# A change to a kernel

A Trainium2 kernel in Tile for eight cores. Each change is traced through the code before it is run; then its result is given, and at the end why.

## The inputs

From the reference program:

~~~python
kernel_name = 'mk_seq_postln_d1_jaxref_r8_3d908b'
~~~

The reference program's inputs, by name, type and shape, before any split over the cores:

~~~text
L0_attn_x: bfloat16 [4, 1024, 128]
L0_attn_ln_w: bfloat16 [128]
L0_attn_ln_b: bfloat16 [128]
L0_attn_W_in: bfloat16 [128, 512]
L0_attn_conv_w: bfloat16 [256, 1, 4]
L0_attn_conv_b: bfloat16 [256]
L0_attn_W_xproj: bfloat16 [256, 136]
L0_attn_W_dt: bfloat16 [8, 256]
L0_attn_b_dt: bfloat16 [256]
L0_attn_A_log: bfloat16 [256, 64]
L0_attn_D: bfloat16 [256]
L0_attn_W_out: bfloat16 [256, 128]
L0_ffn_router_w: bfloat16 [4, 128, 4]
L0_ffn_router_b: bfloat16 [4, 4]
L0_ffn_ln_g: bfloat16 [4, 4, 128]
L0_ffn_ln_b: bfloat16 [4, 4, 128]
L0_ffn_w1: bfloat16 [4, 4, 128, 512]
L0_ffn_b1: bfloat16 [4, 4, 512]
L0_ffn_w2: bfloat16 [4, 4, 512, 128]
L0_ffn_b2: bfloat16 [4, 4, 128]
~~~

## The kernel

This version passes the check below. Lines that stand in the diff are not repeated here, as marked.

~~~python
from contextlib import ExitStack
import concourse.bass as bass
import concourse.tile as tile
from concourse import mybir
from concourse.replica_groups import get_cc_xor_peer_info
DT = mybir.dt
F32, BF = DT.float32, DT.bfloat16
ALU = mybir.AluOpType
AF = mybir.ActivationFunctionType
AX = mybir.AxisListType
PSUM = bass.MemoryType.PSUM
T = 1024
NW = 34
TP = 1056
EPS = 1e-5
P8 = ("core_a", "core_b")
L0 = "L0_attn_"
LF = "L0_ffn_"
def input_shard_spec():
    return {
        L0 + "x": (P8, None, None),
        L0 + "W_dt": (None, "hbm"),
        L0 + "b_dt": ("hbm",),
        L0 + "A_log": ("hbm", None),
        L0 + "D": ("hbm",),
        L0 + "W_out": ("hbm", None),
    }
def _bc(ap, dim, n):
    a = [list(d) for d in ap.ap]
    a.insert(dim, [0, n])
# ... lines 31 to 47 stand in the diff
    i = {k[len(L0):] if k.startswith(L0) else k[len(LF):]: v for k, v in ins.items() if k.startswith(L0)}
    f = {k[len(LF):]: v for k, v in ins.items() if k.startswith(LF)}
    V, S, G, PE, SY = nc.vector, nc.scalar, nc.gpsimd, nc.tensor, nc.sync
    with ExitStack() as es:
        cst = es.enter_context(tc.tile_pool(name="cst", bufs=1))
        big = es.enter_context(tc.tile_pool(name="big", bufs=1))
        wk = es.enter_context(tc.tile_pool(name="wk", bufs=2))
        pid = nc.partition_id()
        h = pid % 2
        man = ExitStack()
        man.enter_context(tc.manual_schedule(engines={mybir.EngineType.PE, mybir.EngineType.Activation,
                                                      mybir.EngineType.DVE, mybir.EngineType.Pool}))
        x_sb = big.tile([128, 8, 128], BF, name="x_sb")
        xv = i["x"][0].rearrange("(t p) m -> p t m", p=128)
        wxi = big.tile([128, 2, 128], BF, name="wxi")
        wz = big.tile([128, 128], BF, name="wz")
        cw = big.tile([128, 2, 512], BF, name="cw")
        wx = big.tile([128, 2, 136], BF, name="wx")
        wdt = cst.tile([8, 128], BF, name="wdt")
        pp = cst.tile([128, 6], BF, name="pp")
        wout = big.tile([128, 128], BF, name="wout")
        alog = big.tile([128, 64], BF, name="alog")
        Win = i["W_in"]
        cwf = i["conv_w"].rearrange("d o k -> o (d k)")
        def col(eng, k, src):
            eng.dma_start(out=pp[:, k : k + 1], in_=src.rearrange("(d o) -> d o", o=1))
        offs = [h * 128, (1 - h) * 128]
        NL = "natural_log_exp_and_others"
        S.preload_act_table_set(NL)
        SY.dma_start(out=x_sb[:, 0:2], in_=xv[:, 0:2])
        SY.dma_start(out=cw[:, 0, :], in_=cwf[:, bass.ds(offs[0] * 4, 512)].broadcast_to([128, 512]))
        SY.dma_start(out=wxi[:, 0, :], in_=Win[:, bass.ds(offs[0], 128)])
        col(S, 0, i["ln_w"])
        col(S, 1, i["ln_b"])
        SY.dma_start(out=cw[:, 1, :], in_=cwf[:, bass.ds(offs[1] * 4, 512)].broadcast_to([128, 512]))
        SY.dma_start(out=wxi[:, 1, :], in_=Win[:, bass.ds(offs[1], 128)])
        col(SY, 4, i["conv_b"][bass.ds(offs[0], 128)])
        SY.dma_start(out=alog[:], in_=i["A_log"][:, :])
        col(SY, 5, i["conv_b"][bass.ds(offs[1], 128)])
        SY.dma_start(out=wx[:, 0, :], in_=i["W_xproj"][bass.ds(offs[0], 128), :])
        SY.dma_start(out=wx[:, 1, :], in_=i["W_xproj"][bass.ds(offs[1], 128), :])
        SY.dma_start(out=wdt[:], in_=i["W_dt"][:, :])
        col(SY, 2, i["b_dt"])
        SY.dma_start(out=x_sb[:, 2:8], in_=xv[:, 2:8])
        SY.dma_start(out=wz[:], in_=Win[:, bass.ds(h * 128 + 256, 128)])
        col(SY, 3, i["D"])
        SY.dma_start(out=wout[:], in_=i["W_out"][:, :])
        ones = cst.tile([128, 128], BF, name="ones")
        V.memset(ones[:], 1.0)
# ... lines 97 to 103 stand in the diff
        u = big.tile([128, 2, TP], BF, name="u")
        sz = big.tile([128, T], BF, name="sz")
        dl = big.tile([128, TP], BF, name="dl")
        dtu = big.tile([128, TP], BF, name="dtu")
        Cb = big.tile([128, TP, 2], BF, name="Cb")
        yg1 = big.tile([128, TP], BF, name="yg1")
        xnT = big.tile([128, 3 + T], BF, name="xnT")
        V.memset(xnT[:, 0:3], 0.0)
        V.memset(u[:, :, T:], 0.0)
        V.memset(dl[:, T:], 0.0)
        V.memset(dtu[:, T:], 0.0)
        mj = cst.tile([128, 8], F32, name="mj")
        V.reduce_sum(mj[:], ident[:].rearrange("p (g a) -> p a g", a=8), axis=AX.X)
        mg = cst.tile([128, 8], F32, name="mg")
        V.reduce_sum(mg[:], ident[:].rearrange("p (d g a) -> p g d a", d=2, g=8), axis=AX.XY)
        mdh = cst.tile([128, 2], F32, name="mdh")
        V.reduce_sum(mdh[:], ident[:].rearrange("p (d a) -> p d a", d=2), axis=AX.X)
        i64 = cst.tile([128, 64], F32, name="i64")
        V.reduce_sum(i64[:], ident[:].rearrange("p (d r) -> p r d", d=2), axis=AX.X)
        ei = cst.tile([128, 64], F32, name="ei")
        V.memset(ei[:, 32:33], 0.0)
        V.tensor_copy(ei[:, 0:32], i64[:, 0:32])
        V.tensor_copy(ei[:, 33:64], i64[:, 32:63])
        mwq = cst.tile([128, 4], F32, name="mwq")
        V.reduce_sum(mwq[:], ei[:].rearrange("p (w t) -> p w t", t=16), axis=AX.X)
        mtf = cst.tile([128, 16], F32, name="mtf")
        V.reduce_sum(mtf[:], ei[:].rearrange("p (w t) -> p t w", t=16), axis=AX.X)
        mt = cst.tile([128, 16], BF, name="mt")
        V.tensor_copy(mt[:], mtf[:])
        ms1 = cst.tile([128, 1], F32, name="ms1")
        V.tensor_scalar(ms1[:], i64[:, 0:1], -1.0, 1.0, op0=ALU.mult, op1=ALU.add)
        mB0 = cst.tile([128, 4, 2], BF, name="mB0")
        mB1 = cst.tile([128, 4, 2], BF, name="mB1")
        xo = big.tile([128, 4, 128], BF, name="xo")
        snd = big.tile([128, 4, 128], BF, name="snd")
        rcv = big.tile([128, 4, 128], BF, name="rcv")
        res = big.tile([128, 4, 128], BF, name="res")
        every = big.tile([128, 8, 4, 128], BF, name="every")
        dA = [big.tile([128, 2, 64, 32], F32, name=f"dA{k}") for k in range(2)]
        for k in range(2):
            G.memset(dA[k][:, :, :, 0:1], 0.0)
        G.memset(every[:], 0.0)
        ps = es.enter_context(tc.tile_pool(name="ps", bufs=1, space=PSUM))
# ... lines 147 to 169 stand in the diff
        def conv(cs, q, tag):
            n = cs.stop - cs.start
            pc = ps.tile([128, n], F32, name="pc", tag=tag, bufs=2 if tag == "d" else 1)
            for k in range(4):
                PE.matmul(pc[:], wck[:, q, k, :], xnT[:, cs.start + k : cs.stop + k], start=k == 0, stop=k == 3)
            return S.activation(u[:, q, cs], pc[:], AF.Silu, bias=ppf[:, 4 + q : 5 + q])
        def gatez(cs, tag):
# ... lines 177 to 205 stand in the diff
            pC = ps.tile([128, cs.stop - cs.start], F32, name="pC", tag=tag)
            for q in range(2):
                PE.matmul(pC[:], wcx[:, q, :], u[:, q, cs], start=q == 0, stop=q == 1)
# ... lines 209 to 222 stand in the diff
        Ad = big.tile([128, 2, 64], BF, name="Ad")
        for d in range(2):
            G.tensor_scalar(Ad[:, d, :], nA[:], mdh[:, d : d + 1], -1.0, op0=ALU.mult, op1=ALU.mult)
        for g in range(8):
            G.tensor_scalar(Aw[:, g, :], Ad[:].rearrange("p d n -> p (d n)"), mg[:, g : g + 1], None, op0=ALU.mult)
        conv(c0, 0, "d")
        first_silu = conv(c0, 1, "d")
        S.preload_act_table_set(NL)
        mjb = cst.tile([128, 8, 62], BF, name="mjb")
        V.tensor_copy(mjb[:], _bc(mj[:], 2, 62))
# ... lines 233 to 240 stand in the diff
        lgr = big.tile([32, 128], BF, name="lgr")
        b1r = big.tile([128, 512], BF, name="b1r")
        b2r = big.tile([128, 512], BF, name="b2r")
        rw = big.tile([128, 4, 4], BF, name="rw")
        rwf = big.tile([128, 4, 4], F32, name="rwf")
        rb = big.tile([1, 16], BF, name="rb")
        rbf = big.tile([1, 16], F32, name="rbf")
        onef = big.tile([1, 128], F32, name="onef")
        G.memset(onef[:], 1.0)
        lgf = big.tile([128, 2, 16], F32, name="lgf")
        tri = big.tile([128, 4, 4], F32, name="tri")
        identf = cst.tile([128, 128], F32, name="identf")
        id2 = cst.tile([128, 128], BF, name="id2")
        def bd_rows(cp):
            t0 = 62 * cp
            pb = ps.tile([128, 128], F32, name="pb", tag="m", bufs=1)
            for d in range(2):
                for q in range(2):
                    PE.matmul(pb[d * 64 : d * 64 + 64, 0:64], u[:, q, t0 : t0 + 64], wx[:, q, 8:72], start=q == 0, stop=q == 1)
            for d in range(2):
                PE.matmul(pb[d * 64 : d * 64 + 64, 64:128], dtu[:, t0 : t0 + 64], ident[:, d * 64 : d * 64 + 64], start=True, stop=True)
            bd = wk.tile([128, 128], BF, name="bd")
            S.copy(bd[:], pb[:])
            return bd
        def spread_delta(cp, E):
            t0 = 62 * cp
            dB = wk.tile([128, 8, 62], BF, name="dB")
            E.tensor_tensor(dB[:], _bc(dl[:, t0 + 1 : t0 + 63], 1, 8), mjb[:], ALU.mult)
            return dB
        def spread_bd(cp, bd, E1, E2):
            lB = wk.tile([128, 4, 2, 64], BF, name="lB", bufs=3)
            mB = mB0 if cp == 0 else mB1
# ... lines 273 to 279 stand in the diff
            PE.matmul(pa[:, :, 0:62], Aw[:, g, :], dB[:], start=True, stop=True)
            return S.activation(dA[cp % 2][:, :, g * 8 : g * 8 + 8, 1:32].rearrange("p w j s -> p j w s"),
                         pa[:, :, 0:62].rearrange("p j (w s) -> p j w s", w=2), AF.Exp)
        NC = 17
        dBs, LR = {}, {}
        dBs[0] = spread_delta(0, V)
        bd0 = bd_rows(0)
        LR[0] = spread_bd(0, bd0, V, V)
        dBs[1] = spread_delta(1, V)
        for g in range(4):
            decay(0, g, dBs[0])
        bd1 = bd_rows(1)
        LR[1] = spread_bd(1, bd1, G, G)
# ... lines 293 to 300 stand in the diff
                G.tensor_scalar(Dd[:, d, w, :], i64[:], ppf[:, 3:4], mdh[:, d : d + 1], op0=ALU.mult, op1=ALU.mult)
        late = []
        late.append(SY.dma_start(out=xo[:], in_=i["x"][0].rearrange("(t r p) m -> p t r m", p=128, r=2)[:, :, bass.ds(h, 1), :].rearrange("p t r m -> p t (r m)")))
        G.memset(b1r[:], 0.0)
        G.memset(b2r[:], 0.0)
        late.append(SY.dma_start(out=lgr[0:16], in_=f["ln_g"].rearrange("l e h -> (l e) h")))
        late.append(SY.dma_start(out=lgr[16:32], in_=f["ln_b"].rearrange("l e h -> (l e) h")))
        late.append(SY.dma_start(out=b1r[0:16], in_=f["b1"].rearrange("l e f -> (l e) f")))
        late.append(SY.dma_start(out=b2r[0:4], in_=f["b2"].rearrange("l e h -> l (e h)")))
        late.append(SY.dma_start(out=rw[:], in_=f["router_w"].rearrange("l h e -> h l e")))
        late.append(SY.dma_start(out=rb[:], in_=f["router_b"].rearrange("(o l) e -> o (l e)", o=1)))
        w1t = []
        for le in range(16):
            t = wk.tile([128, 512], BF, name="w1t", bufs=4)
            late.append(SY.dma_start(out=t[:], in_=f["w1"][le // 4, le % 4]))
            w1t.append(t)
            late.append(SY.dma_start(out=w2[:, le], in_=f["w2"][le // 4, le % 4].rearrange("(c f) h -> f c h", c=4)))
        for dm in late:
            tc.add_manual_dep(dm.ins, first_silu.ins.name, mybir.DependencyInfo(mybir.DependencyClass.Sync, mybir.DependencyReason.DATA), reason="late load")
        coll = es.enter_context(tc.collective(replica_groups=[list(range(8))], shared_outs=[rcv[:], every[:]], sems=8))
        def moe_consts():
            G.tensor_scalar(b1r[:], b1r[:], 1.0 / 128, None, op0=ALU.mult)
            G.tensor_copy(rwf[:], rw[:])
            G.tensor_copy(identf[:], ident[:])
            G.tensor_scalar(id2[:], ident[:], 2.0, None, op0=ALU.mult)
            G.memset(tri[:], 0.0)
            for e in range(1, 4):
                G.memset(tri[:, e, 0:e], 1e-30)
            G.tensor_copy(rbf[:], rb[:])
            pg = ps.tile([128, 32], BF, name="pg", tag="m")
            PE.transpose(pg[:], lgr[:], ident[0:32, 0:32])
            S.copy(lgf[:].rearrange("p a b -> p (a b)"), pg[:])
            G.tensor_tensor(lgf[:, 1], lgf[:, 1], lgf[:, 0], ALU.subtract)
            G.tensor_scalar(lgf[:, 1], lgf[:, 1], 1.0 / 128, None, op0=ALU.mult)
        lws = {}
        def moe_lw(le):
            lw = wk.tile([128, 128], BF, name="lw")
            G.tensor_scalar(lw[:], ident[:], lgf[:, 0, le : le + 1], lgf[:, 1, le : le + 1], op0=ALU.mult, op1=ALU.add)
            lws[le] = lw
        def moe_prep(le):
            pw = ps.tile([128, 512], F32, name="pw", tag="m")
            PE.matmul(pw[:], lws[le][:], w1t[le][:], start=True, stop=False)
            PE.matmul(pw[:], _ap(ident[:, le : le + 1], [(0, 128)]), b1r[:], start=False, stop=True)
            S.copy(w1p[:, le], pw[:])
        own = big.tile([128, 4, 128], F32, name="own")
        ygs = {}
        def gate(t, E):
            cs = slice(t * 256, t * 256 + 256)
            yg = wk.tile([128, 2, 128], BF, name="yg")
            E.tensor_tensor(yg[:].rearrange("p r m -> p (r m)"), yg1[:, cs], sz[:, cs], ALU.mult)
            ygs[t] = yg
        def send(t):
            yg = ygs[t]
            pq = ps.tile([128, 2, 128], F32, name="pq", tag="m")
            PE.matmul(pq[:, 0, :], yg[:, bass.ds(1 - h, 1), :].rearrange("p r m -> p (r m)"), wout[:], start=True, stop=True)
            PE.matmul(pq[:, 1, :], yg[:, bass.ds(h, 1), :].rearrange("p r m -> p (r m)"), wout[:], start=True, stop=False)
            PE.matmul(pq[:, 1, :], id2[:], xo[:, t, :], start=False, stop=True)
            S.copy(snd[:, t, :], pq[:, 0, :])
            S.copy(own[:, t, :], pq[:, 1, :])
            for arm in tc.SwitchCoreId([mybir.EngineType.Pool]):
                peer = get_cc_xor_peer_info(arm.logical, 1, node_id_4=arm.node_id_4)
                coll.remote_dma(rcv[:, t, :], snd[:, t, :], remote_sem=coll.sems[t], pid=peer.peer_pid,
                                routing_id=peer.peer_routing_id, dma_engine_mask=peer.peer_dma_mask)
                coll.wait_inc(coll.sems[t], bin(peer.peer_dma_mask).count("1"), acquire=[rcv[:, t, :]])
        x1 = big.tile([128, 4, 128], F32, name="x1")
        s6 = big.tile([128, 4, 6], F32, name="s6")
        m2 = big.tile([128, 4, 2], F32, name="m2")
        rs = big.tile([128, 4], F32, name="rs")
        ra = big.tile([128, 4, 128], F32, name="ra")
        def norm1(t, E):
            E.tensor_tensor(ra[:, t, :], own[:, t, :], rcv[:, t, :], ALU.add)
        def norm2(t):
            V.bn_stats(s6[:, t, :], ra[:, t, :])
            V.bn_aggr(m2[:, t, :], s6[:, t, :])
        def norm3(t, E):
            S.activation(rs[:, t : t + 1], m2[:, t, 1:2], AF.Ln, bias=epst[:, 0:1])
            S.activation(rs[:, t : t + 1], rs[:, t : t + 1], AF.Exp, scale=-0.5)
            E.tensor_scalar(x1[:, t, :], ra[:, t, :], m2[:, t, 0:1], rs[:, t : t + 1], op0=ALU.subtract, op1=ALU.mult)
        units = [(cp, w, jh) for cp in range(NC) for w in range(2 if cp < NC - 1 else 1) for jh in range(2)]
        hts, pus = {}, {}
        def drive(k):
            cp, w, jh = units[k]
            lB, rD = LR[cp]
            first = cp == 0 and w == 0
            pu = ps.tile([128, 32, 32], F32, name="pu", tag=f"u{jh}", bufs=1)
            for b in range(2):
                j0 = jh * 32 + b * 16
                for q in range(2):
                    PE.matmul(pu[:, b * 16 : b * 16 + 16, q * 16 : q * 16 + 16],
                              lB[:, w * 2 + q].rearrange("p d n -> p (d n)"), rD[:, j0 : j0 + 16, :],
                              start=q == 0, stop=q == 1 and first)
            if not first:
                for b in range(2):
                    j0 = jh * 32 + b * 16
                    src = hts[cp][:, 0, j0 : j0 + 16, 31] if w else hts[cp - 1][:, 1, j0 : j0 + 16, 31]
                    PE.matmul(pu[:, b * 16 : b * 16 + 16, 0], ident[:], src, start=False, stop=True)
            pus[k] = pu
        def scan(k):
            cp, w, jh = units[k]
            V.tensor_tensor_scan(hts[cp][:, w, jh * 32 : jh * 32 + 32, :].rearrange("p j s -> p (j s)"),
                                 dA[cp % 2][:, w, jh * 32 : jh * 32 + 32, :].rearrange("p j s -> p (j s)"),
                                 pus[k][:].rearrange("p j s -> p (j s)"), 0.0, ALU.mult, ALU.add)
        ENDS = (3, 4, 8, 12, 15, 16)
        pys = {"p": None, "p0": 0}
        def contract(cp, s0, s1):
            nw = 2 if cp < NC - 1 else 1
            t0 = 62 * cp
            ht = hts[cp]
            if pys["p"] is None:
                pys["p"] = ps.tile([128, 4, 32, 2, 2], F32, name="py", tag="y", bufs=1)
                pys["p0"] = cp
                npair = min(e for e in ENDS if e >= cp) - cp + 1
                for w in range(nw):
                    for d in range(2):
                        PE.matmul(pys["p"][0 : 64 * nw, 0:npair, :, w, d], Dd[:, d, 0:nw, :].rearrange("p w j -> p (w j)"),
                                  _ap(u[:, 0, 62 * cp + 31 * w :], [(62, npair), (1, 32)]), start=w == 0 and d == 0, stop=False)
            py = pys["p"]
            for s in range(s0, s1):
                PE.matmul(py[0 : 64 * nw, cp - pys["p0"], s, 0:nw], _ap(ht[:, 0, 0, s:], [(32, 64 * nw)]),
                          _ap(Cb[:, t0 + s :, :], [(62, nw), (1, 2)]), start=False, stop=s == 31 and cp in ENDS)
        def evict(cp):
            nw = 2 if cp < NC - 1 else 1
            py, p0 = pys["p"], pys["p0"]
            npair = cp - p0 + 1
            tb = 62 * p0
            for w in range(nw):
                for d in range(2):
                    S.copy(_ap(yg1[d * 64 : d * 64 + 64, tb + 31 * w :], [(62, npair), (1, 32)]),
# ... lines 429 to 454 stand in the diff
            slot = k % 4
            if slot == 0 and cp + 1 < NC:
                hts[cp + 1] = wk.tile([128, 2, 64, 32], BF, name="ht", bufs=3)
            if k + 1 < len(units):
                drive(k + 1)
            scan(k)
            if cp == 0:
# ... lines 462 to 476 stand in the diff
                n = 8 if cp < NC - 1 else 16
                contract(cp - 1, slot * n, slot * n + n)
                if slot == 1 and cp + 2 < NC:
                    bd = bd_rows(cp + 2)
                    dBs[cp + 2] = spread_delta(cp + 2, G)
                    LR[cp + 2] = spread_bd(cp + 2, bd, G, G)
                if slot == 2 and cp == 1:
                    moe_consts()
                    moe_lw(0)
                elif slot % 2 == 0 and 2 <= cp and preps < 16:
                    moe_prep(preps)
# ... lines 488 to 494 stand in the diff
                t = {4: 0, 8: 1, 12: 2}.get(cp - 1)
                if t is not None:
                    todo.setdefault(k + 1, []).append(lambda t=t: gate(t, G))
                    todo.setdefault(k + 2, []).append(lambda t=t: send(t))
# ... lines 499 to 625 stand in the diff
~~~

## The check

Each version is built for the chip and then run in the instruction-level simulator with its race detector on. The run must end, and the outputs must be finite and agree with the reference within bounds. A version can fail by a data race, a semaphore race, a deadlock, NaN or inf, wrong values, a read of memory that it has not written, or a refusal by the build. The simulator fills memory that was never written with NaN and refuses most reads of bytes that still belong to an earlier tile. Tile gives a tile its slot at its first write; tiles of one tag take their slots in the order in which the code first writes them, while other ready work may be reordered; a deadlock over slots is found when the kernel is built.

## Change 1, to the kernel above

~~~diff
--- before.py
+++ after.py
@@ -31,17 +31,6 @@
     return bass.AP(ap.tensor, ap.offset, a)
 def _ap(ap, dims):
     return bass.AP(ap.tensor, ap.offset, [list(ap.ap[0])] + [list(d) for d in dims])
-def newton(V, pool, dst, var, n):
-    a = pool.tile([128, n], F32, name="nw_a")
-    b = pool.tile([128, n], F32, name="nw_b")
-    y = pool.tile([128, n], F32, name="nw_y")
-    V.tensor_scalar(a[:], var, EPS, None, op0=ALU.add)
-    V.tensor_single_scalar(b[:].bitcast(DT.int32), a[:].bitcast(DT.int32), 1, op=ALU.arith_shift_right)
-    V.tensor_scalar(y[:].bitcast(DT.int32), b[:].bitcast(DT.int32), -1.0, float(0x5F3759DF), op0=ALU.mult, op1=ALU.add)
-    for k in range(3):
-        V.tensor_tensor(b[:], y[:], y[:], ALU.mult)
-        V.scalar_tensor_tensor(b[:], b[:], -0.5, a[:], op0=ALU.mult, op1=ALU.mult)
-        V.scalar_tensor_tensor(dst[:] if k == 2 else y[:], b[:], 1.5, y[:], op0=ALU.add, op1=ALU.mult)
 def kernel(tc, ins, outs):
     nc = tc.nc
     out = outs[0]
@@ -97,7 +86,7 @@
         ident = cst.tile([128, 128], BF, name="ident")
         G.affine_select(out=ident[:], in_=ones[:], pattern=[[-1, 128]], base=0, channel_multiplier=1,
                         compare_op=ALU.is_equal, fill=0.0)
-        ec = cst.tile([128, 2], F32, name="ec")
+        ec = cst.tile([128, 6], F32, name="ec")
         V.memset(ec[:], -0.5)
         epst = cst.tile([128, 1], F32, name="epst")
         V.memset(epst[:], EPS)
@@ -147,23 +136,25 @@
         st = big.tile([128, 8, 6], F32, name="st")
         mv = big.tile([128, 8, 2], F32, name="mv")
         rstd = big.tile([128, 8], F32, name="rstd")
-        def ln_stats(t0, t1, act):
+        def ln_stats(t0, t1):
             for t in range(t0, t1):
                 V.bn_stats(st[:, t, :], x_sb[:, t, :])
             for t in range(t0, t1):
                 V.bn_aggr(mv[:, t, :], st[:, t, :])
-            if not act:
-                newton(V, wk, rstd[:, t0:t1], mv[:, t0:t1, 1], t1 - t0)
-                return
-            S.activation(rstd[:, t0:t1], mv[:, t0:t1, 1], AF.Ln, bias=epst[:, 0:1])
-            S.activation(rstd[:, t0:t1], rstd[:, t0:t1], AF.Exp, scale=-0.5)
-        def ln_apply(t0, t1, tag):
+        def ln_hat(t0, t1, E):
+            xh = big.tile([128, t1 - t0, 128], BF, name=f"xh{t0}")
+            for t in range(t0, t1):
+                E.tensor_scalar(xh[:, t - t0, :], x_sb[:, t, :], mv[:, t, 0:1], rstd[:, t : t + 1], op0=ALU.subtract, op1=ALU.mult)
+            return xh
+        def ln_turn(t0, t1, xh, tag, act):
             pt = ps.tile([128, 128 * (t1 - t0)], BF, name="pt", tag=tag)
-            for t in range(t0, t1):
-                xh = wk.tile([128, 128], BF, name="xh", bufs=4)
-                V.tensor_scalar(xh[:], x_sb[:, t, :], mv[:, t, 0:1], rstd[:, t : t + 1], op0=ALU.subtract, op1=ALU.mult)
-                PE.transpose(pt[:, (t - t0) * 128 : (t - t0) * 128 + 128], xh[:], ident[:])
-            V.tensor_scalar(xnT[:, 3 + t0 * 128 : 3 + t1 * 128], pt[:], ppf[:, 0:1], ppf[:, 1:2], op0=ALU.mult, op1=ALU.add)
+            for t in range(t1 - t0):
+                PE.transpose(pt[:, t * 128 : t * 128 + 128], xh[:, t, :], ident[:])
+            dst = xnT[:, 3 + t0 * 128 : 3 + t1 * 128]
+            if act:
+                S.activation(dst, pt[:], AF.Identity, bias=ppf[:, 1:2], scale=ppf[:, 0:1])
+            else:
+                V.tensor_scalar(dst, pt[:], ppf[:, 0:1], ppf[:, 1:2], op0=ALU.mult, op1=ALU.add)
         wck = big.tile([128, 2, 4, 128], BF, name="wck")
         def fold(eng, q):
             eng.tensor_tensor(wck[:, q], _bc(wxi[:, q, :], 1, 4), cw[:, q, :].rearrange("p (d k) -> p k d", k=4), ALU.mult)
@@ -177,29 +168,28 @@
             pz = ps.tile([128, cs.stop - cs.start], F32, name="pz", tag=tag, bufs=2 if tag == "d" else 1)
             PE.matmul(pz[:], wz[:], xnT[:, 3 + cs.start : 3 + cs.stop], start=True, stop=True)
             S.activation(sz[:, cs], pz[:], AF.Silu)
-        def delta(cs, E, tags, between=None):
+        drs = {}
+        def delta_low(cs, E):
             n = cs.stop - cs.start
-            pr = ps.tile([8, n], F32, name="pr", tag=tags[0])
+            pr = ps.tile([8, n], F32, name="pr", tag="m")
             for q in range(2):
                 PE.matmul(pr[:], wx[:, q, 0:8], u[:, q, cs], start=q == 0, stop=q == 1)
-            dr = wk.tile([8, n], BF, name="dr")
-            if E is V:
-                V.tensor_copy(dr[:], pr[:])
-            else:
-                S.copy(dr[:], pr[:])
-            pd = ps.tile([128, n], F32, name="pd", tag=tags[1])
-            PE.matmul(pd[:], wdt[:], dr[:], start=True, stop=True)
-            if between:
-                between()
+            dr = wk.tile([8, n], BF, name=f"dr{cs.start}", bufs=1)
+            (V.tensor_copy if E is V else S.copy)(dr[:], pr[:])
+            drs[cs.start] = dr
+        def delta_soft(cs, E, tag):
+            n = cs.stop - cs.start
+            pd = ps.tile([128, n], F32, name="pd", tag=tag)
+            PE.matmul(pd[:], wdt[:], drs[cs.start][:], start=True, stop=True)
             xx = wk.tile([128, n], F32, name="xx")
             ab = wk.tile([128, n], F32, name="ab")
             S.activation(ab[:], pd[:], AF.Abs, bias=ppf[:, 2:3])
-            if E is V:
-                V.tensor_scalar(xx[:], pd[:], ppf[:, 2:3], 0.0, op0=ALU.add, op1=ALU.max)
-            else:
+            if E is not V:
                 S.activation(xx[:], pd[:], AF.Relu, bias=ppf[:, 2:3])
             S.activation(ab[:], ab[:], AF.Exp, scale=-1.0)
             S.activation(ab[:], ab[:], AF.Ln, bias=1.0)
+            if E is V:
+                V.tensor_scalar(xx[:], pd[:], ppf[:, 2:3], 0.0, op0=ALU.add, op1=ALU.max)
             E.tensor_tensor(dl[:, cs], xx[:], ab[:], ALU.add)
             E.tensor_tensor(dtu[:, cs], dl[:, cs], u[:, 0, cs], ALU.mult)
         def cproj(cs, tag):
@@ -209,14 +199,17 @@
             for d in range(2):
                 S.copy(Cb[d * 64 : d * 64 + 64, cs, d], pC[d * 64 : d * 64 + 64, :])
         c0 = slice(0, 256)
-        ln_stats(0, 2, True)
+        ln_stats(0, 2)
+        S.activation(rstd[:, 0:2], mv[:, 0:2, 1], AF.Ln, bias=epst[:, 0:1])
+        S.activation(rstd[:, 0:2], rstd[:, 0:2], AF.Exp, scale=-0.5)
         nA = big.tile([128, 64], F32, name="nA")
         S.activation(nA[:], alog[:], AF.Exp)
         S.preload_act_table(AF.Silu)
         fold(V, 0)
         ppf = cst.tile([128, 6], F32, name="ppf")
         V.tensor_copy(ppf[:, 0:2], pp[:, 0:2])
-        ln_apply(0, 2, "u0")
+        xh0 = ln_hat(0, 2, V)
+        ln_turn(0, 2, xh0, "u0", False)
         fold(V, 1)
         V.tensor_copy(ppf[:, 4:6], pp[:, 4:6])
         Aw = big.tile([128, 8, 128], BF, name="Aw")
@@ -233,8 +226,15 @@
         V.tensor_tensor(mB0[:], _bc(mwq[:], 2, 2), _bc(mdh[:], 1, 4), ALU.mult)
         V.tensor_copy(ppf[:, 2:3], pp[:, 2:3])
         V.tensor_scalar(mB1[:], mB0[:], ms1[:], None, op0=ALU.mult)
-        delta(c0, V, ("m", "u0"), lambda: ln_stats(2, 8, False))
+        delta_low(c0, V)
+        ln_stats(2, 8)
+        G.tensor_scalar(rstd[:, 2:8], mv[:, 2:8, 1], EPS, None, op0=ALU.add)
+        G.tensor_tensor(rstd[:, 2:8], rstd[:, 2:8], ec[:], ALU.pow)
+        delta_soft(c0, V, "u0")
+        xh1 = ln_hat(2, 8, G)
         wcx = big.tile([128, 2, 128], BF, name="wcx")
+        for q in range(2):
+            G.tensor_copy(wcx[:, q].rearrange("p (d n) -> p d n", d=2), _bc(wx[:, q, 72:136], 1, 2))
         Dd = cst.tile([128, 2, 2, 64], BF, name="Dd")
         w1p = big.tile([128, 16, 512], BF, name="w1p")
         w2 = big.tile([128, 16, 4, 128], BF, name="w2")
@@ -273,7 +273,8 @@
             E1.tensor_tensor(lB[:].rearrange("p a b n -> p (a b) n"), _bc(bd[:, 0:64], 1, 8),
                              _bc(mB[:].rearrange("p a b -> p (a b)"), 2, 64), ALU.mult)
             rD = wk.tile([128, 64, 16], BF, name="rD", bufs=3)
-            E2.tensor_tensor(rD[:], _bc(bd[:, 64:128], 2, 16), _bc(mt[:], 1, 64), ALU.mult)
+            for a, b in ((0, 32), (32, 64)) if E2 is V else ((0, 64),):
+                E2.tensor_tensor(rD[:, a:b], _bc(bd[:, 64 + a : 64 + b], 2, 16), _bc(mt[:], 1, b - a), ALU.mult)
             return lB, rD
         def decay(cp, g, dB):
             pa = ps.tile([128, 8, 64], F32, name="pa", tag="d", bufs=2)
@@ -293,8 +294,6 @@
         G.memset(rcv[:], 0.0)
         G.memset(Cb[0:64, :, 1:2], 0.0)
         G.memset(Cb[64:128, :, 0:1], 0.0)
-        for q in range(2):
-            G.tensor_copy(wcx[:, q].rearrange("p (d n) -> p d n", d=2), _bc(wx[:, q, 72:136], 1, 2))
         G.tensor_copy(ppf[:, 3:4], pp[:, 3:4])
         for d in range(2):
             for w in range(2):
@@ -429,26 +428,145 @@
                            py[w * 64 : w * 64 + 64, 0:npair, :, w, d])
             pys["p"] = None
         c1, c2 = slice(256, 512), slice(512, 1024)
-        def rest(part):
-            if part == 0:
+        def rest(step):
+            if step == 1:
+                ln_turn(2, 8, xh1, "y", True)
+                cproj(c0, "y")
+            elif step == 2:
                 S.preload_act_table(AF.Silu)
-                for c in (c1, c2):
-                    for q in range(2):
-                        conv(c, q, "d")
-            elif part == 1:
+                for q in range(2):
+                    conv(c1, q, "d")
+                conv(c2, 0, "d")
+            elif step == 3:
+                conv(c2, 1, "d")
                 gatez(slice(0, 512), "d")
                 gatez(slice(512, 1024), "d")
                 S.preload_act_table_set(NL)
-                delta(c1, G, ("m", "y"))
-                delta(c2, G, ("m", "y"))
-            else:
-                for c in (slice(0, 512), c2):
-                    cproj(c, "y")
+            elif step == 4:
+                delta_low(c1, G)
+            elif step == 5:
+                delta_soft(c1, G, "m")
+            elif step == 6:
+                cproj(c1, "m")
+            elif step == 8:
+                delta_low(c2, G)
+            elif step == 10:
+                delta_soft(c2, G, "m")
+            elif step == 11:
+                cproj(c2, "m")
+        ms = es.enter_context(tc.tile_pool(name="ms", bufs=2))
+        o = out.rearrange("b (t r p) m -> p t r b m", r=2, p=128)
+        xs = [x1[:, t, :] for t in range(4)]
+        st8, xT8, hh8, cm8 = {}, {}, {}, {}
+        def rsqrt(m):
+            r = ms.tile([128, 1], F32, name="r", bufs=6)
+            G.tensor_scalar(r[:], m[:, 1:2], EPS, None, op0=ALU.add)
+            G.tensor_tensor(r[:], r[:], ec[:, 0:1], ALU.pow)
+            return r
+        def stats(src):
+            sb = ms.tile([128, 6], F32, name="sb", bufs=6)
+            m = ms.tile([128, 2], F32, name="mm", bufs=6)
+            V.bn_stats(sb[:], src)
+            V.bn_aggr(m[:], sb[:])
+            return m, rsqrt(m)
+        def norm(dst, src, mr, E):
+            E.tensor_scalar(dst, src, mr[0][:, 0:1], mr[1][:], op0=ALU.subtract, op1=ALU.mult)
+        def moe_in(k):
+            l, t = divmod(k, 4)
+            x = xs[t]
+            pf = ps.tile([128, 128], F32, name="pf", tag="m")
+            PE.transpose(pf[:], x, identf[:])
+            xf = ms.tile([128, 128], F32, name="xf")
+            S.copy(xf[:], pf[:])
+            xh = ms.tile([128, 128], BF, name="xhm")
+            norm(xh[:], x, st8[t], V)
+            pt = ps.tile([128, 128], BF, name="ptm", tag="y")
+            PE.transpose(pt[:], xh[:], ident[:])
+            xT = ms.tile([128, 128], BF, name="xT")
+            V.tensor_scalar(xT[:], pt[:], 1.0, None, op0=ALU.add)
+            xT8[k] = xT
+            pl = ps.tile([128, 4], F32, name="pl", tag="m")
+            PE.matmul(pl[:], xf[:], rwf[:, l, :], start=True, stop=False)
+            PE.matmul(pl[:], onef[:], rbf[:, l * 4 : l * 4 + 4], start=False, stop=True)
+            lo = ms.tile([128, 4], F32, name="lo")
+            V.tensor_copy(lo[:], pl[:])
+            gt = ms.tile([128, 4, 4], F32, name="gt")
+            V.tensor_tensor(gt[:], _bc(lo[:], 2, 4), _bc(lo[:], 1, 4), ALU.subtract)
+            V.tensor_tensor(gt[:], gt[:], tri[:], ALU.is_lt)
+            rk = ms.tile([128, 4], F32, name="rk")
+            V.reduce_sum(rk[:], gt[:], axis=AX.X)
+            q0 = ms.tile([128, 4], F32, name="q0")
+            q1 = ms.tile([128, 4], F32, name="q1")
+            df = ms.tile([128, 4], F32, name="df")
+            th = ms.tile([128, 2], F32, name="th")
+            cm = ms.tile([128, 4], F32, name="cm", bufs=3)
+            G.tensor_scalar(q0[:], rk[:], 0.0, 0.5, op0=ALU.is_equal, op1=ALU.mult)
+            G.tensor_scalar(q1[:], rk[:], 1.0, 0.5, op0=ALU.is_equal, op1=ALU.mult)
+            G.tensor_tensor(df[:], q0[:], q1[:], ALU.subtract)
+            G.tensor_tensor(q0[:], q0[:], q1[:], ALU.add)
+            G.tensor_tensor(lo[:], lo[:], df[:], ALU.mult)
+            cm8[k] = (lo, df, q0, th, cm)
+        def moe_weights(k):
+            lo, df, q0, th, cm = cm8[k]
+            V.reduce_sum(th[:, 0:1], lo[:], axis=AX.X)
+            S.activation(th[:, 1:2], th[:, 0:1], AF.Tanh)
+            V.scalar_tensor_tensor(cm[:], df[:], th[:, 1:2], q0[:], op0=ALU.mult, op1=ALU.add)
+        def moe_up(k, part, early):
+            l = k // 4
+            if part == 0:
+                hh8[k] = ms.tile([128, 16, 128], BF, name="hh", bufs=3)
+            for a in range(part * 8, part * 8 + 8, 4 if early else 8):
+                n = 4 if early else 8
+                ph = ps.tile([128, n, 128], F32, name="ph", tag="d" if early else f"u{part}", bufs=2 if early else 1)
+                for c in range(n):
+                    fc = a + c
+                    PE.matmul(ph[:, c, :], w1p[:, l * 4 + fc // 4, (fc % 4) * 128 : (fc % 4) * 128 + 128], xT8[k][:], start=True, stop=True)
+                S.activation(hh8[k][:, a : a + n, :], ph[:], AF.Gelu)
+        def moe_down(k):
+            l, t = divmod(k, 4)
+            hh, cm = hh8.pop(k), cm8.pop(k)[4]
+            py2 = ps.tile([128, 512], F32, name="py2", tag="d", bufs=2)
+            PE.matmul(py2[:], _ap(ident[:, l : l + 1], [(0, 128)]), b2r[:], start=True, stop=False)
+            for e in range(4):
+                for c in range(4):
+                    PE.matmul(py2[:, e * 128 : e * 128 + 128], hh[:, e * 4 + c, :], w2[:, l * 4 + e, c, :],
+                              start=False, stop=e == 3 and c == 3)
+            xn = ms.tile([128, 128], F32, name="xn", bufs=8)
+            for e in range(4):
+                V.scalar_tensor_tensor(xn[:], py2[:, e * 128 : e * 128 + 128], cm[:, e : e + 1],
+                                       xs[t] if e == 0 else xn[:], op0=ALU.mult, op1=ALU.add)
+            xs[t] = xn[:]
+            if l < 3:
+                st8[t] = stats(xs[t])
+        fins = {}
+        def final_sum(t):
+            fin = ms.tile([128, 128], F32, name="fin", bufs=4)
+            V.tensor_tensor(fin[:], xs[t], x1[:, t, :], ALU.add)
+            fins[t] = (fin, stats(fin[:]))
+        def final_send(t):
+            fin, mr = fins[t]
+            norm(res[:, t, :], fin[:], mr, V)
+            for arm in tc.SwitchCoreId([mybir.EngineType.Pool]):
+                rank = arm.logical % 8
+                if rank:
+                    peer = get_cc_xor_peer_info(arm.logical, rank, node_id_4=arm.node_id_4)
+                    coll.remote_dma(every[:, rank, t, :], res[:, t, :], remote_sem=coll.sems[4 + t], pid=peer.peer_pid,
+                                    routing_id=peer.peer_routing_id, dma_engine_mask=peer.peer_dma_mask)
+                else:
+                    inc = sum(bin(get_cc_xor_peer_info(arm.logical ^ k, k, node_id_4=arm.node_id_4).peer_dma_mask).count("1") for k in range(1, 8))
+                    coll.wait_inc(coll.sems[4 + t], inc, acquire=[every[:, :, t, :]])
+            SY.dma_start(out=o[:, t, 0, 0, :], in_=res[:, t, :])
+            ev = every[:].rearrange("p (b r) t m -> p b r t m", r=2)
+            SY.dma_start(out=o[:, t, 1, :, :], in_=ev[:, :, 1, t, :])
+            SY.dma_start(out=o[:, t, 0, 1:, :], in_=ev[:, 1:, 0, t, :])
+        tail = {
+            61: [lambda: st8.__setitem__(0, stats(x1[:, 0, :])), lambda: st8.__setitem__(1, stats(x1[:, 1, :]))],
+            64: [lambda: st8.__setitem__(2, stats(x1[:, 2, :])), lambda: moe_in(0), lambda: moe_weights(0), lambda: moe_up(0, 0, True), lambda: moe_up(0, 1, True)],
+        }
         hts[0] = wk.tile([128, 2, 64, 32], BF, name="ht", bufs=3)
         drive(0)
         for g in range(4, 8):
             decay(0, g, dBs[0])
-        ln_apply(2, 8, "y")
         todo = {}
         preps = 0
         for k, (cp, w, jh) in enumerate(units):
@@ -462,15 +580,11 @@
                 if slot < 2:
                     for g in range(slot * 4, slot * 4 + 4):
                         decay(1, g, dBs[1])
-                else:
-                    rest(slot - 2)
                 if slot == 1:
                     bd = bd_rows(2)
                     dBs[2] = spread_delta(2, G)
                     LR[2] = spread_bd(2, bd, G, G)
             else:
-                if cp == 1 and slot == 0:
-                    rest(2)
                 if cp + 1 < NC:
                     for g in (slot * 2, slot * 2 + 1):
                         last_exp = decay(cp + 1, g, dBs[cp + 1])
@@ -488,7 +602,12 @@
                     preps += 1
                     if preps < 16:
                         moe_lw(preps)
+            rest(k)
             for fn in todo.pop(k, []):
+                fn()
+            if k == 63:
+                S.preload_act_table(AF.Gelu)
+            for fn in tail.get(k, []):
                 fn()
             if cp >= 1 and k % 4 == (3 if cp < NC - 1 else 1) and cp - 1 in ENDS:
                 evict(cp - 1)
@@ -499,127 +618,38 @@
                     todo.setdefault(k + 4, []).append(lambda t=t: norm1(t, G))
                     todo.setdefault(k + 7, []).append(lambda t=t: norm2(t))
                     todo.setdefault(k + 8, []).append(lambda t=t: norm3(t, G))
-        for k in sorted(todo):
-            for fn in todo[k]:
-                fn()
+        moe_in(1)
+        moe_weights(1)
+        moe_up(1, 0, True)
         contract(NC - 1, 0, 32)
         evict(NC - 1)
         gate(3, V)
         send(3)
+        moe_up(1, 1, True)
+        moe_in(2)
+        moe_weights(2)
+        for k in range(2, 17):
+            l, t = divmod(k, 4)
+            if k == 2:
+                norm1(3, V)
+                norm2(3)
+                r3 = rsqrt(m2[:, 3, :])
+                V.tensor_scalar(x1[:, 3, :], ra[:, 3, :], m2[:, 3, 0:1], r3[:], op0=ALU.subtract, op1=ALU.mult)
+                moe_down(0)
+                st8[3] = stats(x1[:, 3, :])
+            if k < 16:
+                moe_up(k, 0, False)
+            if 2 < k < 15 or k == 2:
+                moe_in(k + 1)
+            if k < 16:
+                moe_up(k, 1, False)
+            if 2 <= k < 15:
+                moe_weights(k + 1)
+            if k > 2 or k == 2:
+                moe_down(k - 1)
+            if k >= 13:
+                final_sum(k - 13)
+            if k >= 14:
+                final_send(k - 14)
+        final_send(3)
         man.close()
-        ms = es.enter_context(tc.tile_pool(name="ms", bufs=2))
-        o = out.rearrange("b (t r p) m -> p t r b m", r=2, p=128)
-        def rsqrt(n, m):
-            r = ms.tile([128, n], F32, name=f"r{n}", bufs=4)
-            G.tensor_scalar(r[:], m[:, :, 1], EPS, None, op0=ALU.add)
-            G.tensor_tensor(r[:], r[:], ec[:, 0:n], ALU.pow)
-            return r
-        def stats(src):
-            n = src.shape[1]
-            s = ms.tile([128, n, 6], F32, name=f"s{n}", bufs=4)
-            m = ms.tile([128, n, 2], F32, name=f"m{n}", bufs=4)
-            for t in range(n):
-                V.bn_stats(s[:, t, :], src[:, t, :])
-            for t in range(n):
-                V.bn_aggr(m[:, t, :], s[:, t, :])
-            return m, rsqrt(n, m)
-        def norm(dst, src, m, r):
-            for t in range(src.shape[1]):
-                V.tensor_scalar(dst[:, t, :], src[:, t, :], m[:, t, 0:1], r[:, t : t + 1], op0=ALU.subtract, op1=ALU.mult)
-        def route(l, x):
-            n = x.shape[1]
-            pf = ps.tile([128, n * 128], F32, name="pf", tag="m")
-            for t in range(n):
-                PE.transpose(pf[:, t * 128 : t * 128 + 128], x[:, t, :], identf[:])
-            xf = ms.tile([128, n * 128], F32, name=f"xf{n}")
-            S.copy(xf[:], pf[:])
-            pl = ps.tile([128, n, 4], F32, name="pl", tag="m")
-            for t in range(n):
-                PE.matmul(pl[:, t, :], xf[:, t * 128 : t * 128 + 128], rwf[:, l, :], start=True, stop=False)
-                PE.matmul(pl[:, t, :], onef[:], rbf[:, l * 4 : l * 4 + 4], start=False, stop=True)
-            lo = ms.tile([128, n, 4], F32, name=f"lo{n}")
-            V.tensor_copy(lo[:], pl[:])
-            gt = ms.tile([128, n, 4, 4], F32, name=f"gt{n}")
-            V.tensor_tensor(gt[:], _bc(lo[:], 3, 4), _bc(lo[:], 2, 4), ALU.subtract)
-            V.tensor_tensor(gt[:], gt[:], _bc(tri[:], 1, n), ALU.is_lt)
-            rk = ms.tile([128, n, 4], F32, name=f"rk{n}")
-            V.reduce_sum(rk[:], gt[:], axis=AX.X)
-            q0 = ms.tile([128, n, 4], F32, name=f"q0{n}")
-            q1 = ms.tile([128, n, 4], F32, name=f"q1{n}")
-            df = ms.tile([128, n, 4], F32, name=f"df{n}")
-            G.tensor_scalar(q0[:], rk[:], 0.0, 0.5, op0=ALU.is_equal, op1=ALU.mult)
-            G.tensor_scalar(q1[:], rk[:], 1.0, 0.5, op0=ALU.is_equal, op1=ALU.mult)
-            G.tensor_tensor(df[:], q0[:], q1[:], ALU.subtract)
-            G.tensor_tensor(q0[:], q0[:], q1[:], ALU.add)
-            G.tensor_tensor(lo[:], lo[:], df[:], ALU.mult)
-            th = ms.tile([128, n], F32, name=f"th{n}")
-            cm = ms.tile([128, n, 4], F32, name=f"cm{n}")
-            V.reduce_sum(th[:], lo[:], axis=AX.X)
-            S.activation(th[:], th[:], AF.Tanh)
-            G.tensor_tensor(df[:], df[:], _bc(th[:], 2, 4), ALU.mult)
-            G.tensor_tensor(cm[:], df[:], q0[:], ALU.add)
-            return cm
-        def layer(l, x, first=None):
-            n = x.shape[1]
-            m, r = stats(x)
-            xh = ms.tile([128, n, 128], BF, name=f"xhm{n}")
-            norm(xh, x, m, r)
-            pt = ps.tile([128, n * 128], BF, name="ptm", tag="y")
-            for t in range(n):
-                PE.transpose(pt[:, t * 128 : t * 128 + 128], xh[:, t, :], ident[:])
-            xT = ms.tile([128, n * 128], BF, name=f"xT{n}")
-            V.tensor_scalar(xT[:], pt[:], 1.0, None, op0=ALU.add)
-            N = n * 128
-            hh = ms.tile([128, 16, N], BF, name=f"hh{n}", bufs=2)
-            per = 1024 // N
-            for k in range(16 // per):
-                ph = ps.tile([128, per, N], F32, name="ph", tag=f"u{k % 2}")
-                for c in range(per):
-                    fc = k * per + c
-                    PE.matmul(ph[:, c, :], w1p[:, l * 4 + fc // 4, (fc % 4) * 128 : (fc % 4) * 128 + 128], xT[:], start=True, stop=True)
-                a = S.activation(hh[:, k * per : k * per + per, :], ph[:], AF.Gelu)
-                if first is not None:
-                    tc.add_manual_dep(a.ins, first.ins.name, mybir.DependencyInfo(mybir.DependencyClass.NoSync, mybir.DependencyReason.DATA), reason="table order")
-            cm = route(l, x)
-            xn = ms.tile([128, n, 128], F32, name=f"xn{n}", bufs=4)
-            for t in range(n):
-                py2 = ps.tile([128, 512], F32, name="py2", tag="d", bufs=2)
-                PE.matmul(py2[:], _ap(ident[:, l : l + 1], [(0, 128)]), b2r[:], start=True, stop=False)
-                for e in range(4):
-                    for c in range(4):
-                        PE.matmul(py2[:, e * 128 : e * 128 + 128], hh[:, e * 4 + c, t * 128 : t * 128 + 128],
-                                  w2[:, l * 4 + e, c, :], start=False, stop=e == 3 and c == 3)
-                for e in range(4):
-                    V.scalar_tensor_tensor(xn[:, t, :], py2[:, e * 128 : e * 128 + 128], cm[:, t, e : e + 1],
-                                           x[:, t, :] if e == 0 else xn[:, t, :], op0=ALU.mult, op1=ALU.add)
-            return xn
-        GROUPS = [(0, 2), (2, 4)]
-        norm1(3, V)
-        norm2(3)
-        r3 = rsqrt(1, m2[:, 3:4, :])
-        V.tensor_scalar(x1[:, 3, :], ra[:, 3, :], m2[:, 3, 0:1], r3[:], op0=ALU.subtract, op1=ALU.mult)
-        xs = [x1[:, a:b, :] for a, b in GROUPS]
-        for l in range(4):
-            for g in range(len(GROUPS)):
-                xs[g] = layer(l, xs[g], last_exp if l == 0 else None)
-        for g, (a, b) in enumerate(GROUPS):
-            gs = slice(a, b)
-            n = b - a
-            fin = ms.tile([128, n, 128], F32, name="fin")
-            V.tensor_tensor(fin[:], xs[g][:], x1[:, gs, :], ALU.add)
-            m, r = stats(fin)
-            norm(res[:, gs, :], fin, m, r)
-            for arm in tc.SwitchCoreId([mybir.EngineType.Pool]):
-                rank = arm.logical % 8
-                if rank:
-                    peer = get_cc_xor_peer_info(arm.logical, rank, node_id_4=arm.node_id_4)
-                    coll.remote_dma(every[:, rank, gs, :], res[:, gs, :], remote_sem=coll.sems[4 + g], pid=peer.peer_pid,
-                                    routing_id=peer.peer_routing_id, dma_engine_mask=peer.peer_dma_mask)
-                else:
-                    inc = sum(bin(get_cc_xor_peer_info(arm.logical ^ k, k, node_id_4=arm.node_id_4).peer_dma_mask).count("1") for k in range(1, 8))
-                    coll.wait_inc(coll.sems[4 + g], inc, acquire=[every[:, :, gs, :]])
-            SY.dma_start(out=o[:, gs, 0, 0, :], in_=res[:, gs, :])
-            ev = every[:].rearrange("p (b r) t m -> p b r t m", r=2)
-            for t in range(a, b):
-                SY.dma_start(out=o[:, t, 1, :, :], in_=ev[:, :, 1, t, :])
-                S.dma_start(out=o[:, t, 0, 1:, :], in_=ev[:, 1:, 0, t, :])
~~~

### Trace

1. The diff, hunk by hunk.
 - `newton` is deleted; `ec` grows from 2 to 6 columns.
 - `ln_stats`/`ln_apply` become `ln_stats`, `ln_hat` (big tiles `xh0`, `xh2`) and `ln_turn` (PSUM `pt`, tag passed in).
 - `delta` splits into `delta_low` (tag "m", tiles `dr0`, `dr256`, `dr512`) and `delta_soft`.
 - Start: `rstd[:, 2:8]` now comes from Pool with `pow`; the `wcx` copies move earlier.
 - `spread_bd`: `rD` is written in two halves on Vector.
 - `rest(step)` is called for every k. The `ms` pool and per-tile `moe_*` functions are defined before the loop, with tags "m", "y", "d", "u0", "u1".
 - `tail` adds work at k=61 and k=64; a Gelu table load is added at k=63.
 - After the loop there is a new pipeline over k=2..16, and `man.close()` moves to the end. `coll.sems[4+t]` is now per tile.

2. `rstd` on Pool. `G.tensor_scalar(rstd[:, 2:8], mv[:, 2:8, 1], EPS...)` follows `ln_stats(2, 8)`, which writes `mv[:, 2:8]`. The `pow` operand `ec[:]` is [128, 6] filled with -0.5, so its shape equals the slice. All operands are SBUF, so Pool may read them. The later `ec[:, 0:1]` fits `r` of [128, 1].

3. Does `wcx` have its source early enough? `wx` is loaded by two DMAs at the start, and `wcx` is written before `cproj(c0, "y")` at k=1. Tile tracks that dependency.

4. Is every part of `u`, `dl`, `dtu`, `Cb` written before it is read? `rest(1)` writes `xnT` from column 259 and `Cb` 0..255; `rest(2)` and `rest(3)` write `u` 256..1023; `rest(5)` and `rest(10)` write `dl`, `dtu` for c1 and c2; `rest(6)` and `rest(11)` write `Cb` for c1 and c2.
 `bd_rows(4)` reads 248..311 and is issued at cp=2, slot 1, k=9, after k=5. `bd_rows(8)` reads 496..559 at k=25, after k=10. `bd_rows(3)` at k=5 reads 186..249, inside c0. `contract(0)` at k=4 reads `Cb` up to 62; `contract(4)` at k=20 reads up to 310, after k=6; `contract(8)` at k=36 reads up to 558, after k=11. The D product that starts the group of cp=5..8 reads `u` to 558 at k=24. Each closes on the `rest` step named.

5. Does deleting `for k in sorted(todo)` drop work? The last key comes from cp-1=12, at cp=13, k=55: gate 56, send 57, norm1 59, norm2 62, norm3 63. All lie below 66, so nothing is left over. `stats(x1[:, 2, :])` at 64 follows norm3 at 63, and tile 1 was normalised at k=47, before 61.

6. Are `w1p`, `rwf`, `tri`, `identf` ready at k=64? `moe_consts` runs at cp=1 slot 2. `moe_prep` runs at slots 0 and 2 from cp=2, so 16 preps end at cp=9. They are ready.

7. PSUM size: each `pu` is [128, 1024] fp32, 4 KiB, two banks, so "u0" and "u1" take four; "d" has two buffers of one bank; "m" and "y" take one each. That is 8 banks. Early `ph` is 4×128×4 = 2 KiB in "d"; late `ph` is 4 KiB in "u". `py2` is one bank. No growth.
 SBUF: `hh` goes from 2×8 KiB to 3×4 KiB, and `xf`, `xhm`, `xT` halve, against 2 KiB of `xh` tiles less the old 1 KiB. Net use falls.

8. Tag "y", one buffer: `pys["p"] = ps.tile([128, 4, 32, 2, 2], ... tag="y", bufs=1)`. The users in code order are `pt` and `pC` at k=1 (both read out there by ScalarE), then `py` groups, with `ENDS = (3, 4, 8, 12, 15, 16)`, and `ptm` in `moe_in`, the last `py` group (16) coming after the first two `ptm`. The first `py` is opened by `contract(0, ...)` at k=4, after `pt` and `pC`, so that end is clean. At the other end, is `py` released before `ptm`?
 `units` has 16×4+2 = 66 entries, so k=64 is (16, 0, 0) and k=65 is (16, 0, 1). The group opened at cp-1=13 (k=56) ends at 15. `contract(15, ...)` runs at cp=16 with n=16: k=64 does s=0..15 and k=65 does s=16..31. `evict(cp - 1)` needs `k % 4 == 1` for cp=16, so it runs at k=65.

9. `tail[64]` contains `moe_in(0)`, run inside the body at k=64. That function executes `pt = ps.tile([128, 128], BF, name="ptm", tag="y")` and `PE.transpose(pt[:], xh[:], ident[:])`. At that point `py` of cp 13..15 has received only half of contract 15. Its remaining accessors, the 16 matmuls of `contract(15, 16, 32)` and the `S.copy` instructions of `evict(15)`, are all written later, at k=65.
 The tag has one slot, so the transpose needs the release of `py`, and a release waits for all accessors of the tile.

10. Can the scheduler move those matmuls ahead of the transpose? `man.enter_context(tc.manual_schedule(engines={mybir.EngineType.PE, ...}))` covers PE and Activation, and `man.close()` now stands after the whole pipeline, where it formerly preceded all MoE layers. The name and engine list say that these engines keep the written order. In that order PE must do the transpose, then `contract(15, 16, 32)`. The transpose waits for `evict(15)`, `evict(15)` waits for those matmuls, and the matmuls stand behind the transpose. This is a cycle with no timing in it.

11. Would a different order within k=64 save it? The printed sequence is `rest(k)`, `todo`, the table load, `tail`, then the `if ... evict(cp - 1)`; at k=64, `64 % 4` is 0, so no evict occurs. The cycle stands.

12. The other places, briefly.
 - After the loop, `moe_in(1)` uses "y" after evict(15) at k=65 and before `contract(NC - 1, 0, 32)` opens the next `py`; `moe_in(2)` follows `evict(NC - 1)`. Both are clean.
 - `moe_up(0, ...)` uses "d", whose decay tiles end at k=63, since decay needs cp+1 < 17. Its two parts make four `ph` tiles, each read by its Gelu before the next reuse.
 - Late `ph` in "u0"/"u1" comes after all `pu` are scanned.
 - `hh` has 3 buffers, with at most k-1 and k live.
 - `cm` has 3 buffers: k-1 is read in `moe_down(k - 1)`, with k and k+1 already written. That is exactly three.
 - `xn` has 8 buffers for four live tiles; `fin` has 4 for four.
 - `coll.sems[4 + t]` reaches index 7 with `sems=8`.
 - `scalar_tensor_tensor` reads one PSUM tensor, which the Trainium skill's PSUM page allows; it warns only of a second PSUM input.

13. Weighing: the one fault found is the slot cycle on tag "y" at k=64, certain on any schedule that keeps PE in written order. Its only escape is a builder that reorders both PE and Activation despite the manual schedule, since on Activation `evict(15)` stands behind the Gelus of `moe_up(0, ...)`, which need the transpose. It should be met when the kernel is built, before any value is computed. The forecast is a deadlock.

Verdict before the run: it deadlocks (chance of passing: 5 in 100).

### Result

The version deadlocked.

~~~text
concourse.bass_interp.DeadlockException: Deadlock detected!
Tile ptm_5462 (needed by I-5463, InstMatmult from kernel.py::484) is waiting for a slot of tag 'y' of pool 'ps' (bufs=1); all of that tag's slots are held by py_4188.
If the tiles on a line above must be live at the same time, raise bufs= for their tag or give some of them another tag.
Core 0, ins I-5465, InstTensorScalarPtr from kernel.py::486 deadlocked waiting for instruction I-5463, InstMatmult from kernel.py::484 to complete in instruction I-5465
Core 0, ins I-5467, InstMatmult from kernel.py::489 deadlocked waiting for instruction I-5463, InstMatmult from kernel.py::484 to start in instruction I-5467
Core 0, ins I-5468, InstMatmult from kernel.py::490 deadlocked waiting for instruction I-5467, InstMatmult from kernel.py::489 to start in instruction I-5468
Core 0, ins I-5470, InstTensorCopy from kernel.py::492 deadlocked waiting for instruction I-5468, InstMatmult from kernel.py::490 to complete in instruction I-5470
Core 0, ins I-5470, InstTensorCopy from kernel.py::492 deadlocked waiting for instruction I-5465, InstTensorScalarPtr from kernel.py::486 to start in instruction I-5470
Core 0, ins I-5472, InstTensorTensor from kernel.py::494 deadlocked waiting for instruction I-5470, InstTensorCopy from kernel.py::492 to complete in instruction I-5472
Core 0, ins I-5473, InstTensorTensor from kernel.py::495 deadlocked waiting for instruction I-5472, InstTensorTensor from kernel.py::494 to complete in instruction I-5473
Core 0, ins I-5475, InstTensorReduce from kernel.py::497 deadlocked waiting for instruction I-5473, InstTensorTensor from kernel.py::495 to complete in instruction I-5475
Core 0, ins I-5481, InstTensorScalarPtr from kernel.py::503 deadlocked waiting for instruction I-5475, InstTensorReduce from kernel.py::497 to complete in instruction I-5481
Core 0, ins I-5482, InstTensorScalarPtr from kernels/tile_own_54acb680
~~~

## Trying a fix

Steps 8 to 10 found it: ptm_5462 is the `ptm` tile of `moe_in(0)` at k=64, I-5463 its transpose, and py_4188 the open `py` of cp 13 to 15. One edit moves `ptm` to tag "m", whose users on both sides are read out before it.

~~~diff
--- before.py
+++ after.py
@@ -481,5 +481,5 @@
             xh = ms.tile([128, 128], BF, name="xhm")
             norm(xh[:], x, st8[t], V)
-            pt = ps.tile([128, 128], BF, name="ptm", tag="y")
+            pt = ps.tile([128, 128], BF, name="ptm", tag="m")
             PE.transpose(pt[:], xh[:], ident[:])
             xT = ms.tile([128, 128], BF, name="xT")
~~~

In `moe_in` the order on tag "m" becomes `pf`, its `S.copy`, `ptm`, its `V.tensor_scalar`, then `pl`, so each release precedes the next first write, and `py` no longer blocks PE. The tile takes 256 bytes of a bank that "m" already owns, so the total stays at eight banks. The remaining risk is a second fault behind the deadlock, in the per-tile sends or the SBUF total; the counts of `cm`, `hh` and `xT` close. Chance of passing: 80 in 100.

The patched version passed the check.

The run confirms that the slot cycle is gone and that no second fault stops the check; the patched version was not run on a chip. The patch cures the fault for the check. It gives up a separate bank for every `ptm`, which now waits for the `S.copy` of `pf`. "Read out before it" is false of `pl`, written after `ptm` is read. Writing `moe_in(0)` and its followers after the loop would also avoid the cycle.

## Why change 1 failed

A tag with one buffer gives its slot to the next tile only after all accessors of the old tile, and under `tc.manual_schedule(...)` PE keeps written order. The message shows the tile waiting for the slot that `py` holds, and the next matmul waiting for the transpose to start. The printed lines do not reach the matmuls of `contract(15, 16, 32)`; that they stand behind the transpose, and that `evict(15)` waits for them, is read from the code. Before the change every `ptm` was written after `evict(NC - 1)` and after `man.close()`, so no `py` was still open.

On a chip. The build stops while the instructions are being ordered, so no program exists and nothing reaches a chip.

The trace in hindsight. The forecast before the first run, a deadlock, was right, and steps 8 to 10 decided it. Step 12 counts four live `xn` tiles, but after the first layer `moe_down` still reads the old tile as `xs[t]` while it writes the new one, so five are live for a moment; 8 buffers hold them.

Step 10 inferred written order on PE from the name `manual_schedule` and its engine list, and the message supports that. It also settles step 13's doubt: the builder did not reorder both PE and Activation. Step 12 clears `moe_in(1)` and `moe_in(2)` on tag "y". The patched version puts every `ptm` on "m", so its pass does not test that clearance. The trace named no second fault, and the passing run met none.

To carry over. When work is moved into a manually scheduled loop, list for each tag that the moved work uses the tiles that hold its buffers at that point. If none is free, check that no access of the tile whose slot is needed stands, on an engine that keeps written order, behind the new tile's first write or behind work that waits for that write, and that none waits for anything that does. Here those accesses were the last accumulating matmuls and the eviction.
